# A change to a kernel

A Trainium2 kernel in Tile. Each change is traced through the code before it is run; then its result is given, and at the end why.

## The kernel

This version passes the check below. Lines that stand in the diff are not repeated here, as marked.

~~~python
from contextlib import ExitStack
import concourse.bass as bass
import concourse.tile as tile
from concourse import mybir
from concourse.masks import make_identity
from concourse._compat import with_exitstack
F32 = mybir.dt.float32
I32 = mybir.dt.int32
AF = mybir.ActivationFunctionType
ALU = mybir.AluOpType
AX = mybir.AxisListType
PSUM = bass.MemoryType.PSUM
P = 128
NEG = -1.0e30
EPS = 1e-5
@with_exitstack
def kernel_body(ctx: ExitStack, tc: tile.TileContext, a: dict, out: bass.AP):
    nc = tc.nc
    NB, S, D = a["x"].shape
    assert S == P
    T = NB * S
    KD = D // P
    H, HD = 16, 16
    HH = H // KD
    VW = HD + 2
    GB = 4
    NG = NB // GB
    GT = GB * S
    E0, F0 = a["L0_ffn_W2"].shape[0], a["L0_ffn_W2"].shape[1]
# ... lines 30 to 37 stand in the diff
    ps_t = ctx.enter_context(tc.tile_pool(name="ps_t", bufs=2, space=PSUM))
    ps_o = ctx.enter_context(tc.tile_pool(name="ps_o", bufs=2, space=PSUM))
    def psum_a(name):
        return ps_a.tile([P, 2, 512], F32, tag="a", name=name)
    def psum_t(name):
        return ps_t.tile([P, 512], F32, tag="t", name=name)
# ... lines 44 to 83 stand in the diff
        load_w("L1_ffn_router_w", E1, nc.gpsimd),
    ]
    router_b = load_row("L1_ffn_router_b", E1, nc.gpsimd)
# ... lines 87 to 94 stand in the diff
    nc.gpsimd.memset(expo, -0.5)
    causal = const.tile([P, P], F32, name="causal")
    nc.gpsimd.memset(causal, 0.0)
    nc.gpsimd.affine_select(
        out=causal, in_=causal, compare_op=ALU.is_ge, fill=NEG,
        base=0, pattern=[[-1, P]], channel_multiplier=1,
    )
    heads = const.tile([P, HH], F32, name="heads")
    nc.gpsimd.memset(heads, 1.0)
    nc.gpsimd.affine_select(
        out=heads, in_=heads, compare_op=ALU.is_ge, fill=0.0,
        base=0, pattern=[[-HD, HH]], channel_multiplier=1,
    )
    nc.gpsimd.affine_select(
        out=heads, in_=heads, compare_op=ALU.is_ge, fill=0.0,
        base=HD - 1, pattern=[[HD, HH]], channel_multiplier=-1,
    )
    rank = const.tile([P, E0], F32, name="rank")
    nc.gpsimd.iota(
# ... lines 114 to 126 stand in the diff
            nc.vector.bn_stats(st[:, i, :], x_sb[:, g * GB + i, :])
            nc.vector.bn_aggr(mv[:, i, :], st[:, i, :])
        rstd = small.tile([P, GB], F32, tag="rstd", name=f"rstd_{name}")
        nc.gpsimd.tensor_scalar(rstd, mv[:, :, 1], EPS, None, ALU.add)
        nc.gpsimd.tensor_tensor(rstd, rstd, expo, ALU.pow)
# ... lines 132 to 138 stand in the diff
                    ALU.subtract, ALU.mult,
                )
                for k in range(KD):
                    c = k * 2 + j
                    nc.tensor.transpose(
                        pt[:, c * P : (c + 1) * P], xn[:, k * P : (k + 1) * P], ident
                    )
            nc.scalar.copy(
# ... lines 147 to 153 stand in the diff
            groups = {}
            def prepare(g):
                n = f"{layer}_{g}"
                cT = ap.tile([P, KD, GT], F32, tag="cT", name=f"cT_{n}")
                nc.sync.dma_start(
                    cT,
                    a["ctxT"][:, g * GT : (g + 1) * GT].rearrange("(k p) t -> p k t", p=P),
                )
                if layer == 0 and g + 1 < NG:
                    load_x(g + 1)
                kT = ap.tile([P, KD, GT], F32, tag="kT", name=f"kT_{n}")
                ps = psum_a(f"psk_{n}")
                for m in range(KD):
                    for k in range(KD):
                        nc.tensor.matmul(
                            ps[:, m, :], w["Wk"][:, k, m * P : (m + 1) * P], cT[:, k, :],
                            start=(k == 0), stop=(k == KD - 1),
                        )
                for m in range(KD):
                    nc.scalar.activation(
                        kT[:, m, :], ps[:, m, :], AF.Identity, bias=w["bk"][:, m : m + 1]
                    )
                v = ap.tile([P, GB, H, VW], F32, tag="v", name=f"v_{n}")
                nc.gpsimd.memset(v[:, :, :, HD : HD + 1], 1.0)
                for i in range(GB):
                    ps = psum_o(f"psv_{n}_{i}")
                    for k in range(KD):
                        nc.tensor.matmul(
                            ps[:, :D], cT[:, k, i * P : (i + 1) * P], w["Wv"][:, k, :],
                            start=(k == 0), stop=(k == KD - 1),
                        )
                    nc.vector.tensor_tensor(
                        v[:, i, :, 0:HD],
                        ps[:, :D].rearrange("p (h d) -> p h d", d=HD),
                        w["bv"].rearrange("p (h d) -> p h d", d=HD),
                        ALU.add,
                    )
                nT = ap.tile([P, KD, GT], F32, tag="nT", name=f"nT_{n}")
                norm_T(g, nT, 0, f"q{n}")
                qT = ap.tile([P, KD, GT], F32, tag="qT", name=f"qT_{n}")
                ps = psum_a(f"psq_{n}")
                for m in range(KD):
                    for k in range(KD):
                        nc.tensor.matmul(
                            ps[:, m, :], w["Wq"][:, k, m * P : (m + 1) * P], nT[:, k, :],
                            start=(k == 0), stop=(k == KD - 1),
                        )
                for m in range(KD):
                    nc.vector.tensor_scalar(
                        qT[:, m, :], ps[:, m, :], w["bq"][:, m : m + 1], None, ALU.add
                    )
                groups[g] = (qT, kT, v)
            def scores(b, m):
# ... lines 207 to 213 stand in the diff
                    heads.unsqueeze(2).broadcast_to([P, HH, P]),
                    ALU.mult,
                )
                ps = psum_a(f"pss_{n}")
                kdf = kd.rearrange("p h k -> p (h k)")
                for j in range(2):
                    nc.tensor.matmul(
                        ps[:, j, :], qT[:, m, cols], kdf[:, j * 512 : (j + 1) * 512],
# ... lines 222 to 228 stand in the diff
                    )
                    s = p
                mx = small.tile([P, HH], F32, tag="mx", name=f"mx_{n}")
                nc.vector.tensor_reduce(mx, s, AX.X, ALU.max)
                nc.vector.tensor_tensor(
                    p, s, mx.unsqueeze(2).broadcast_to([P, HH, P]), ALU.subtract
                )
                scale = QK_SCALE if layer == 0 else qscale[:, b : b + 1]
                nc.scalar.activation(p, p, AF.Exp, scale=scale)
                return p
            av = {}
            def values(b, m, p):
                n = f"{layer}_{b}_{m}"
                v = groups[b // GB][2]
                if m == 0:
                    av[b] = psum_o(f"pso_{n}")
                o = av[b]
                for j in range(2):
# ... lines 247 to 253 stand in the diff
                        nc.tensor.matmul(
                            o[:, h * VW : h * VW + HD + 1],
                            pT[:, i * P : (i + 1) * P],
                            v[:, b % GB, h, 0 : HD + 1],
                            start=True, stop=True,
                        )
            def finish(b):
                n = f"{layer}_{b}"
                o = av.pop(b)[:, : H * VW].rearrange("p (h d) -> p h d", d=VW)
                rs = small.tile([P, H], F32, tag="rs", name=f"rs_{n}")
                nc.vector.reciprocal(rs, o[:, :, HD])
                osb = ap.tile([P, H, HD], F32, tag="osb", name=f"osb_{n}")
                nc.vector.tensor_tensor(
                    osb, o[:, :, 0:HD], rs.unsqueeze(2).broadcast_to([P, H, HD]), ALU.mult
                )
                of = osb.rearrange("p h d -> p (h d)")
                pt = psum_t(f"ot_{n}")
                for k in range(KD):
                    nc.tensor.transpose(
                        pt[:, k * P : (k + 1) * P], of[:, k * P : (k + 1) * P], ident
                    )
                oT = ap.tile([P, D], F32, tag="oT", name=f"oT_{n}")
                nc.scalar.copy(oT, pt[:, :D])
                py = psum_o(f"py_{n}")
                for k in range(KD):
                    nc.tensor.matmul(
                        py[:, :D], oT[:, k * P : (k + 1) * P], w["Wo"][:, k, :],
                        start=(k == 0), stop=(k == KD - 1),
                    )
                y = ap.tile([P, D], F32, tag="y", name=f"y_{n}")
                nc.vector.tensor_tensor(y, py[:, :D], w["bo"], ALU.add)
                nc.vector.scalar_tensor_tensor(
# ... lines 286 to 298 stand in the diff
                src = ps[:, : GB * E].rearrange("p (b e) -> p b e", e=E)
                if layer == 0:
                    nc.vector.tensor_copy(dst, src)
                else:
# ... lines 303 to 308 stand in the diff
                todo.setdefault(u, []).append((fn, args))
            prepare(0)
            u = 0
            while u < len(units) or todo:
                if u < len(units):
                    b, m = units[u]
                    if u % (GB * KD) == GB * KD - 3 and b // GB + 1 < NG:
                        prepare(b // GB + 1)
                    later(u + 1, values, b, m, scores(b, m))
                    if m == KD - 1:
                        later(u + 2, finish, b)
                        if b % GB == GB - 1:
                            later(u + 4, route, b // GB)
# ... lines 322 to 340 stand in the diff
            if i == 0:
                cur = tmp("rest")
                nc.vector.scalar_tensor_tensor(cur, hot, NEG, sc, ALU.mult, ALU.add)
        return found
    def combine(cg, found, gates, layer, E, name):
        shape = [P, NB, E]
        (h1, _), (h2, _) = found
        for h, gate in zip((h1, h2), gates):
# ... lines 349 to 358 stand in the diff
    nc.vector.tensor_reduce(mx0, lg0, AX.X, ALU.max)
    nc.vector.tensor_tensor(lg0, lg0, mx0.unsqueeze(2).broadcast_to(shape0), ALU.subtract)
    nc.scalar.activation(lg0, lg0, AF.Exp)
    sm0 = small.tile([P, NB], F32, name="sm0", bufs=1)
    nc.vector.tensor_reduce(sm0, lg0, AX.X, ALU.add)
    nc.vector.reciprocal(sm0, sm0)
    nc.vector.tensor_tensor(lg0, lg0, sm0.unsqueeze(2).broadcast_to(shape0), ALU.mult)
    found0 = top2(lg0, E0, "r0")
    combine(cg0, found0, [m for _, m in found0], 0, E0, "r0")
    with tc.tile_pool(name="f0", bufs=3) as fp:
        def up0(e, tb, w1, nch):
            hT = fp.tile([P, 2, GT], F32, tag="hT", name=f"h0_{e}_{tb}")
            for c in range(nch):
                ps = psum_a(f"pu0_{e}_{tb}_{c}")
                for j in range(2):
                    col = (j * nch + c) * P
                    for k in range(KD):
                        nc.tensor.matmul(
                            ps[:, j, :], w1[:, k, col : col + P],
                            xnT[:, k, tb * GT : (tb + 1) * GT],
                            start=(k == 0), stop=(k == KD - 1),
                        )
                sg = fp.tile([P, GT], F32, tag="sg", name=f"sg_{e}_{tb}_{c}")
                nc.scalar.activation(sg, ps[:, 1, :], AF.Silu)
                nc.vector.tensor_tensor(hT[:, c, :], ps[:, 0, :], sg, ALU.mult)
            return hT
        def down0(e, tb, hT, w2, nch):
            for i in range(0, GB, 2):
                po = psum_o(f"po0_{e}_{tb}_{i}")
                for j in range(2):
                    for c in range(nch):
                        nc.tensor.matmul(
                            po[:, j * D : (j + 1) * D],
                            hT[:, c, (i + j) * P : (i + j + 1) * P],
                            w2[:, c, :],
                            start=(c == 0), stop=(c == nch - 1),
                        )
                for j in range(2):
                    t = tb * GB + i + j
                    gate = tgf[:, 0:1] if e < 0 else cg0[:, t, e : e + 1]
                    nc.vector.scalar_tensor_tensor(
                        x_sb[:, t, :], po[:, j * D : (j + 1) * D], gate, x_sb[:, t, :],
                        ALU.mult, ALU.add,
                    )
        pending = None
        for e in range(-1, E0):
            if e < 0:
                w1, w2, nch = ws1, ws2, 2
            else:
                w1 = w0p.tile([P, KD, 2 * F0], F32, tag="w1", name=f"w01_{e}")
                nc.sync.dma_start(w1, a["L0_ffn_W1"][e].rearrange("(k p) f -> p k f", p=P))
                w2 = w0p.tile([P, 1, D], F32, tag="w2", name=f"w02_{e}")
                nc.sync.dma_start(w2[:, 0, :], a["L0_ffn_W2"][e])
                nch = 1
            for tb in range(NG):
                hT = up0(e, tb, w1, nch)
                if pending is not None:
# ... lines 416 to 507 stand in the diff
    a = {k: v for k, v in n.items() if k not in ("ctx_1024", "mask_BxS_ik0")}
    d = n["x"].shape[-1]
    a["ctxT"] = n["ctx_1024"].reshape(-1, d).T
    a["mask"] = n["mask_BxS_ik0"].T
    for layer in range(2):
        for s in ("q", "k"):
            a[f"L{layer}_xattn_b{s}"] = n[f"L{layer}_xattn_b{s}"].reshape(-1, P).T
    for s in ("q", "k", "v", "o"):
        a[f"L1_xattn_W{s}"] = n[f"L1_xattn_W{s}"].T
    a["L0_ffn_Wg"] = n["L0_ffn_Wg"].T
    a["L1_ffn_b1"] = n["L1_ffn_b1"].reshape(-1, P).T
    return {k: np.ascontiguousarray(v) for k, v in a.items()}
def kernel(**inputs):
    import numpy as _np
    import concourse.bacc as _bacc
    import concourse.tile as _tile
    from concourse import mybir as _mybir
    from concourse.bass_utils import run_bass_kernel_spmd as _run
    nc = _bacc.Bacc("TRN2", target_bir_lowering=False, num_devices=1)
    shape = tuple(inputs["x"].shape)
    arrays, args = {}, {}
    for name, v in _laid_out(inputs).items():
        arrays[f"in_{name}_dram"] = v
        args[name] = nc.dram_tensor(
            f"in_{name}_dram", v.shape, _mybir.dt.from_np(v.dtype), kind="ExternalInput"
        ).ap()
    out = nc.dram_tensor(
        "out_0_dram", shape, _mybir.dt.from_np(_np.dtype("float32")), kind="ExternalOutput"
    ).ap()
    with _tile.TileContext(nc) as tc:
        kernel_body(tc, args, out)
    r = _run(nc, [arrays], core_ids=[0])
    return r.results[0]["out_0_dram"]
~~~

## The check

Each version is built for the chip and then run in the instruction-level simulator with its race detector on. The run must end, and the outputs must be finite and agree with the reference within bounds. A version can fail by a data race, a semaphore race, a deadlock, NaN or inf, wrong values, a read of memory that it has not written, or a refusal by the build. The simulator fills memory that was never written with NaN and refuses most reads of bytes that still belong to an earlier tile. Tile gives a tile its slot at its first write; tiles of one tag take their slots in the order in which the code first writes them, while other ready work may be reordered; a deadlock over slots is found when the kernel is built.

## Change 1, to the kernel above

~~~diff
--- before.py
+++ after.py
@@ -30,8 +30,11 @@
     E1, F1 = a["L1_ffn_W1"].shape[0], a["L1_ffn_W1"].shape[2]
     FC1 = F1 // P
     QK_SCALE = 0.25
+    NT1 = 2 * T // P + E1 - 1
+    RW = D + 4
     const = ctx.enter_context(tc.tile_pool(name="const", bufs=1))
     res = ctx.enter_context(tc.tile_pool(name="res", bufs=1))
+    x0p = ExitStack()
     wp = ctx.enter_context(tc.tile_pool(name="wp", bufs=1))
     small = ctx.enter_context(tc.tile_pool(name="small", bufs=3))
     ps_a = ctx.enter_context(tc.tile_pool(name="ps_a", bufs=2, space=PSUM))
@@ -44,40 +47,39 @@
     def psum_o(name):
         return ps_o.tile([P, 512], F32, tag="o", name=name)
     x_sb = res.tile([P, NB, D], F32, name="x_sb")
-    xnT = res.tile([P, KD, T], F32, name="xnT")
+    xnp = x0p.enter_context(tc.tile_pool(name="xnp", bufs=1))
+    xnT = xnp.tile([P, KD, T], F32, name="xnT")
     def load_x(g):
         nc.sync.dma_start(
             x_sb[:, g * GB : (g + 1) * GB, :],
             a["x"][g * GB : (g + 1) * GB].rearrange("b p d -> p b d"),
         )
-    def load_cols(name, shape, engine):
-        t = const.tile(shape, a[name].dtype, name=f"c_{name}")
+    def load_cols(name, shape, engine, pool=None):
+        t = (pool or const).tile(shape, a[name].dtype, name=f"c_{name}")
         engine.dma_start(t, a[name])
         return t
-    def load_row(name, n, engine):
-        t = const.tile([P, n], F32, name=f"r_{name}")
+    def load_row(name, n, engine, pool=None):
+        t = (pool or const).tile([P, n], F32, name=f"r_{name}")
         engine.dma_start(t, a[name].rearrange("(o n) -> o n", o=1).broadcast_to([P, n]))
         return t
-    def load_w(name, n, engine):
-        t = wp.tile([P, KD, n], F32, name=f"w_{name}")
+    def load_w(name, n, engine, pool=None):
+        t = (pool or wp).tile([P, KD, n], F32, name=f"w_{name}")
         engine.dma_start(t, a[name].rearrange("(k p) n -> p k n", p=P))
         return t
     load_x(0)
-    attn_w = []
-    for layer in range(2):
-        eng = nc.scalar if layer == 0 else nc.gpsimd
+    def load_attn(layer, eng, pool):
         pre = f"L{layer}_xattn_"
         w = {}
         for s in ("k", "q", "v", "o"):
-            w["W" + s] = load_w(pre + "W" + s, D, eng)
+            w["W" + s] = load_w(pre + "W" + s, D, eng, pool)
             if s in ("k", "q"):
-                w["b" + s] = load_cols(pre + "b" + s, [P, KD], eng)
+                w["b" + s] = load_cols(pre + "b" + s, [P, KD], eng, pool)
             else:
-                w["b" + s] = load_row(pre + "b" + s, D, eng)
-        attn_w.append(w)
-        if layer == 0:
-            gx = load_row("g_xattn", 2, eng)
-            gf = load_row("g_ffn", 2, eng)
+                w["b" + s] = load_row(pre + "b" + s, D, eng, pool)
+        return w
+    attn_w = [load_attn(0, nc.scalar, xnp)]
+    gx = load_row("g_xattn", 2, nc.scalar)
+    gf = load_row("g_ffn", 2, nc.scalar)
     mask_i = load_cols("mask", [P, NB], nc.gpsimd)
     router_w = [
         load_w("L0_ffn_Wg", E0, nc.gpsimd),
@@ -87,8 +89,8 @@
     b1_sb = load_cols("L1_ffn_b1", [P, E1 * FC1], nc.gpsimd)
     b2_sb = const.tile([E1, D], F32, name="b2_sb")
     nc.gpsimd.dma_start(b2_sb, a["L1_ffn_b2"])
-    ws1 = load_w("L0_ffn_Ws1", 2 * D, nc.gpsimd)
-    ws2 = load_w("L0_ffn_Ws2", D, nc.gpsimd)
+    ws1 = load_w("L0_ffn_Ws1", 2 * D, nc.gpsimd, xnp)
+    ws2 = load_w("L0_ffn_Ws2", D, nc.gpsimd, xnp)
     ident = const.tile([P, P], F32, name="ident")
     make_identity(nc, ident)
     expo = const.tile([P, GB], F32, name="expo")
@@ -114,13 +116,51 @@
         rank, pattern=[[-1, E0]], base=E0, channel_multiplier=0,
         allow_small_or_imprecise_dtypes=True,
     )
+    tri = const.tile([P, P], F32, name="tri")
+    nc.gpsimd.memset(tri, 1.0)
+    nc.gpsimd.affine_select(
+        out=tri, in_=tri, compare_op=ALU.is_gt, fill=0.0,
+        base=0, pattern=[[1, P]], channel_multiplier=-1,
+    )
+    ones = const.tile([P, P], F32, name="ones")
+    nc.gpsimd.memset(ones, 1.0)
+    pidx = const.tile([P, 1], F32, name="pidx")
+    nc.gpsimd.iota(
+        pidx, pattern=[[0, 1]], base=0, channel_multiplier=1,
+        allow_small_or_imprecise_dtypes=True,
+    )
+    spare = const.tile([P, 1], I32, name="spare")
+    nc.gpsimd.iota(spare, pattern=[[0, 1]], base=T, channel_multiplier=1)
+    tokid = const.tile([P, NB], I32, name="tokid")
+    nc.gpsimd.iota(tokid, pattern=[[S, NB]], base=0, channel_multiplier=1)
+    eidx = const.tile([P, E1], F32, name="eidx")
+    nc.gpsimd.iota(
+        eidx, pattern=[[1, E1]], base=0, channel_multiplier=0,
+        allow_small_or_imprecise_dtypes=True,
+    )
+    ebase = const.tile([P, E1], F32, name="ebase")
+    nc.gpsimd.iota(
+        ebase, pattern=[[T, E1]], base=0, channel_multiplier=0,
+        allow_small_or_imprecise_dtypes=True,
+    )
+    iidx = const.tile([P, NT1], F32, name="iidx")
+    nc.gpsimd.iota(
+        iidx, pattern=[[1, NT1]], base=0, channel_multiplier=0,
+        allow_small_or_imprecise_dtypes=True,
+    )
+    low = const.tile([P, E1, E1], F32, name="low")
+    nc.gpsimd.memset(low, 1.0)
+    nc.gpsimd.affine_select(
+        out=low, in_=low, compare_op=ALU.is_ge, fill=0.0,
+        base=0, pattern=[[1, E1], [-1, E1]], channel_multiplier=0,
+    )
     tgx = const.tile([P, 2], F32, name="tgx")
     nc.scalar.activation(tgx, gx, AF.Tanh)
     tgf = const.tile([P, 2], F32, name="tgf")
     nc.scalar.activation(tgf, gf, AF.Tanh)
     qscale = const.tile([P, NB], F32, name="qscale")
     nc.vector.tensor_scalar(qscale, mask_i, 0.0, QK_SCALE, ALU.not_equal, ALU.mult)
-    def norm_T(g, dst, off, name):
+    def norm_T(g, dst, off, name, rows=None):
         st = small.tile([P, GB, 6], F32, tag="st", name=f"st_{name}")
         mv = small.tile([P, GB, 2], F32, tag="mv", name=f"mv_{name}")
         for i in range(GB):
@@ -132,7 +172,10 @@
         for i in range(0, GB, 2):
             pt = psum_t(f"nt_{name}_{i}")
             for j in range(2):
-                xn = small.tile([P, D], F32, tag="xn", name=f"xn_{name}_{i + j}")
+                if rows is None:
+                    xn = small.tile([P, D], F32, tag="xn", name=f"xn_{name}_{i + j}")
+                else:
+                    xn = rows[:, i + j, :D]
                 nc.vector.tensor_scalar(
                     xn, x_sb[:, g * GB + i + j, :],
                     mv[:, i + j, 0:1], rstd[:, i + j : i + j + 1],
@@ -147,7 +190,7 @@
                 dst[:, :, off + i * P : off + (i + 2) * P],
                 pt.rearrange("p (k t) -> p k t", k=KD),
             )
-    def attention(layer, logits, E):
+    def attention(layer, logits, E, dispatch=None):
         w = attn_w[layer]
         rw = router_w[layer]
         with tc.tile_pool(name=f"at{layer}", bufs=2) as ap:
@@ -207,7 +250,7 @@
                 n = f"{layer}_{b}_{m}"
                 qT, kT, _ = groups[b // GB]
                 cols = slice((b % GB) * P, (b % GB + 1) * P)
-                kd = ap.tile([P, HH, P], F32, tag="kd", name=f"kd_{n}", bufs=3)
+                kd = ap.tile([P, HH, P], F32, tag="kd", name=f"kd_{n}", bufs=3 - layer)
                 nc.gpsimd.tensor_tensor(
                     kd,
                     kT[:, m, cols].unsqueeze(1).broadcast_to([P, HH, P]),
@@ -222,7 +265,7 @@
                         start=True, stop=True,
                     )
                 s = ps.rearrange("p j (h k) -> p (j h) k", k=P)
-                p = ap.tile([P, HH, P], F32, tag="p", name=f"p_{n}", bufs=4)
+                p = ap.tile([P, HH, P], F32, tag="p", name=f"p_{n}", bufs=4 - layer)
                 if layer == 0:
                     nc.vector.tensor_tensor(
                         p, s, causal.unsqueeze(1).broadcast_to([P, HH, P]), ALU.add
@@ -247,7 +290,7 @@
                     pt = psum_t(f"pt_{n}_{j}")
                     for i in range(4):
                         nc.tensor.transpose(pt[:, i * P : (i + 1) * P], p[:, j * 4 + i, :], ident)
-                    pT = ap.tile([P, 512], F32, tag="pT", name=f"pT_{n}_{j}", bufs=4)
+                    pT = ap.tile([P, 512], F32, tag="pT", name=f"pT_{n}_{j}", bufs=4 - layer)
                     nc.scalar.copy(pT, pt)
                     for i in range(4):
                         h = m * HH + j * 4 + i
@@ -286,13 +329,19 @@
                     x_sb[:, b, :], y, tgx[:, layer : layer + 1], x_sb[:, b, :], ALU.mult, ALU.add
                 )
             def route(g):
-                norm_T(g, xnT, g * GT, f"f{layer}_{g}")
+                rows = None
+                if dispatch is None:
+                    xnT_g, t0 = xnT, g * GT
+                else:
+                    rows = rowp.tile([P, GB, RW], F32, tag="rows", name=f"rows_{g}")
+                    xnT_g, t0 = ap.tile([P, KD, GT], F32, tag="nT", name=f"xg_{g}"), 0
+                norm_T(g, xnT_g, t0, f"f{layer}_{g}", rows)
                 ps = psum_o(f"pr_{layer}_{g}")
                 for i in range(GB):
-                    t = g * GT + i * P
+                    t = t0 + i * P
                     for k in range(KD):
                         nc.tensor.matmul(
-                            ps[:, i * E : (i + 1) * E], xnT[:, k, t : t + P], rw[:, k, :],
+                            ps[:, i * E : (i + 1) * E], xnT_g[:, k, t : t + P], rw[:, k, :],
                             start=(k == 0), stop=(k == KD - 1),
                         )
                 dst = logits[:, g * GB : (g + 1) * GB, :]
@@ -303,6 +352,8 @@
                     nc.vector.tensor_tensor(
                         dst, src, router_b.unsqueeze(1).broadcast_to([P, GB, E]), ALU.add
                     )
+                if dispatch is not None:
+                    dispatch(g, dst, rows)
             units = [(b, m) for b in range(NB) for m in range(KD)]
             todo = {}
             def later(u, fn, *args):
@@ -322,19 +373,19 @@
                 for fn, args in todo.pop(u, []):
                     fn(*args)
                 u += 1
-    def top2(sc, E, name):
-        shape = [P, NB, E]
+    def top2(sc, E, name, nb=NB):
+        shape = [P, nb, E]
         def tmp(tag, shp=shape):
             return small.tile(shp, F32, tag=f"{tag}{len(shp)}", name=f"{tag}_{name}", bufs=2)
         rk = rank[:, E0 - E :].unsqueeze(1).broadcast_to(shape)
         cur, found = sc, []
         for i in range(2):
-            m = tmp(f"m{i}", [P, NB])
+            m = tmp(f"m{i}", [P, nb])
             nc.vector.tensor_reduce(m, cur, AX.X, ALU.max)
             hot = tmp(f"hot{i}")
             nc.vector.tensor_tensor(hot, cur, m.unsqueeze(2).broadcast_to(shape), ALU.is_equal)
             nc.vector.tensor_tensor(hot, hot, rk, ALU.mult)
-            first = tmp("first", [P, NB])
+            first = tmp("first", [P, nb])
             nc.vector.tensor_reduce(first, hot, AX.X, ALU.max)
             nc.vector.tensor_tensor(hot, hot, first.unsqueeze(2).broadcast_to(shape), ALU.is_equal)
             found.append((hot, m))
@@ -349,10 +400,21 @@
             nc.vector.tensor_tensor(h, h, gate.unsqueeze(2).broadcast_to(shape), ALU.mult)
         nc.vector.tensor_tensor(h1, h1, h2, ALU.add)
         nc.vector.tensor_scalar(cg, h1, tgf[:, layer : layer + 1], None, ALU.mult)
-    w0p = ctx.enter_context(tc.tile_pool(name="w0p", bufs=4))
-    w1p = ctx.enter_context(tc.tile_pool(name="w1p", bufs=2))
+    w0p = x0p.enter_context(tc.tile_pool(name="w0p", bufs=4))
     lg0 = res.tile([P, NB, E0], F32, name="lg0")
     attention(0, lg0, E0)
+    w1p = ctx.enter_context(tc.tile_pool(name="w1p", bufs=1, side="right"))
+    wa1p = ExitStack()
+    attn_w.append(
+        load_attn(1, nc.gpsimd, wa1p.enter_context(tc.tile_pool(name="wa1", bufs=1, side="right")))
+    )
+    WE = KD * F1
+    w1_sb = w1p.tile([P, E1 * WE], F32, name="w1_sb")
+    for e in range(E1):
+        nc.sync.dma_start(
+            w1_sb[:, e * WE : (e + 1) * WE].rearrange("p (k f) -> p k f", k=KD),
+            a["L1_ffn_W1"][e].rearrange("(k p) f -> p k f", p=P),
+        )
     cg0 = res.tile([P, NB, E0], F32, name="cg0")
     shape0 = [P, NB, E0]
     mx0 = small.tile([P, NB], F32, name="mx0", bufs=1)
@@ -416,92 +478,239 @@
                     down0(*pending)
                 pending = (e, tb, hT, w2, nch)
         down0(*pending)
+    x0p.close()
+    xs = tc.dram_tile([E1 * T, RW], F32, name="xs")
+    xacc = tc.dram_tile([T + P, D], F32, name="xacc")
+    rowp = ctx.enter_context(tc.tile_pool(name="rowp", bufs=2))
+    cnt = res.tile([P, NB + 1, E1], F32, name="cnt")
+    nc.vector.memset(cnt[:, 0, :], 0.0)
+    cg1 = res.tile([P, NB, E1], F32, name="cg1")
     lg1 = res.tile([P, NB, E1], F32, name="lg1")
-    attention(1, lg1, E1)
-    cg1 = res.tile([P, NB, E1], F32, name="cg1")
-    found1 = top2(lg1, E1, "r1")
-    (_, s1), (_, s2) = found1
-    ex = small.tile([P, NB], F32, name="ex1", bufs=1)
-    nc.vector.tensor_tensor(ex, s2, s1, ALU.subtract)
-    nc.scalar.activation(ex, ex, AF.Exp)
-    g1 = small.tile([P, NB], F32, name="g11", bufs=1)
-    nc.vector.tensor_scalar(g1, ex, 1.0, None, ALU.add)
-    nc.vector.reciprocal(g1, g1)
-    nc.vector.tensor_tensor(ex, ex, g1, ALU.mult)
-    combine(cg1, found1, [g1, ex], 1, E1, "r1")
-    with tc.tile_pool(name="f1", bufs=2) as fp:
-        def up1(e, tb, w1):
-            hT = fp.tile([P, FC1, GT], F32, tag="hT", name=f"h1_{e}_{tb}")
-            for f in range(0, FC1, 2):
-                ps = psum_a(f"pu1_{e}_{tb}_{f}")
-                for j in range(2):
-                    for k in range(KD):
-                        nc.tensor.matmul(
-                            ps[:, j, :], w1[:, k, (f + j) * P : (f + j + 1) * P],
-                            xnT[:, k, tb * GT : (tb + 1) * GT],
-                            start=(k == 0), stop=(k == KD - 1),
-                        )
-                bias = b1_sb[:, e * FC1 + f : e * FC1 + f + 2]
-                nc.scalar.activation(hT[:, f, :], ps[:, 0, :], AF.Relu, bias=bias[:, 0:1])
-                nc.vector.tensor_scalar(
-                    hT[:, f + 1, :], ps[:, 1, :], bias[:, 1:2], 0.0, ALU.add, ALU.max
-                )
-            return hT
-        def down1(e, tb, hT, w2):
-            for i in range(0, GB, 2):
-                po = psum_o(f"po1_{e}_{tb}_{i}")
-                for j in range(2):
-                    for c in range(FC1):
-                        nc.tensor.matmul(
-                            po[:, j * D : (j + 1) * D],
-                            hT[:, c, (i + j) * P : (i + j + 1) * P],
-                            w2[:, c, :],
-                            start=(c == 0), stop=(c == FC1 - 1),
-                        )
-                for j in range(2):
-                    t = tb * GB + i + j
-                    nc.vector.scalar_tensor_tensor(
-                        x_sb[:, t, :], po[:, j * D : (j + 1) * D], cg1[:, t, e : e + 1],
-                        x_sb[:, t, :], ALU.mult, ALU.add,
-                    )
-            if e == E1 - 1:
-                nc.sync.dma_start(
-                    out[tb * GB : (tb + 1) * GB].rearrange("b p d -> p b d"),
-                    x_sb[:, tb * GB : (tb + 1) * GB, :],
-                )
-        def output_bias(g):
-            pt = psum_t(f"ct_{g}")
-            for i in range(GB):
-                nc.tensor.transpose(pt[:E1, i * P : (i + 1) * P], cg1[:, g * GB + i, :], ident)
-            cT = fp.tile([E1, GT], F32, tag="cgT", name=f"cgT_{g}")
-            nc.scalar.copy(cT, pt[:E1, :])
-            for i in range(0, GB, 2):
-                po = psum_o(f"pb_{g}_{i}")
-                for j in range(2):
-                    nc.tensor.matmul(
-                        po[:, j * D : (j + 1) * D],
-                        cT[:, (i + j) * P : (i + j + 1) * P], b2_sb,
-                        start=True, stop=True,
-                    )
-                nc.vector.tensor_tensor(
-                    x_sb[:, g * GB + i : g * GB + i + 2, :],
-                    po.rearrange("p (j d) -> p j d", d=D),
-                    x_sb[:, g * GB + i : g * GB + i + 2, :], ALU.add,
-                )
-        pending = None
-        for e in range(E1):
-            w1 = w1p.tile([P, KD, F1], F32, tag="w1", name=f"w11_{e}")
-            nc.sync.dma_start(w1, a["L1_ffn_W1"][e].rearrange("(k p) f -> p k f", p=P))
-            w2 = w1p.tile([P, FC1, D], F32, tag="w2", name=f"w12_{e}")
-            nc.sync.dma_start(w2, a["L1_ffn_W2"][e].rearrange("(c p) d -> p c d", p=P))
-            for tb in range(NG):
-                hT = up1(e, tb, w1)
-                if pending is not None:
-                    down1(*pending)
-                if e == 1:
-                    output_bias(tb)
-                pending = (e, tb, hT, w2)
-        down1(*pending)
+    def send(g, sc, rows):
+        shape = [P, GB, E1]
+        bc = lambda t: t.unsqueeze(2).broadcast_to(shape)
+        row = lambda t: t.unsqueeze(1).broadcast_to(shape)
+        def tmp(tag, shp, dt=F32):
+            return small.tile(shp, dt, tag=tag, name=f"{tag}_{g}", bufs=2)
+        (h1, s1), (h2, s2) = top2(sc, E1, f"r1_{g}", GB)
+        ex = tmp("ex", [P, GB])
+        nc.vector.tensor_tensor(ex, s2, s1, ALU.subtract)
+        nc.scalar.activation(ex, ex, AF.Exp)
+        g1 = tmp("g1", [P, GB])
+        nc.vector.tensor_scalar(g1, ex, 1.0, None, ALU.add)
+        nc.vector.reciprocal(g1, g1)
+        nc.vector.tensor_scalar(g1, g1, tgf[:, 1:2], None, ALU.mult)
+        nc.vector.tensor_copy(rows[:, :, D + 2], g1)
+        nc.vector.tensor_tensor(rows[:, :, D + 3], ex, g1, ALU.mult)
+        nc.vector.tensor_copy(rows[:, :, D].bitcast(I32), tokid[:, g * GB : (g + 1) * GB])
+        m = tmp("m", shape)
+        nc.vector.tensor_tensor(m, h1, h2, ALU.add)
+        ps = psum_o(f"rank_{g}")
+        n = GB * E1
+        mf = m.rearrange("p b e -> p (b e)")
+        nc.tensor.matmul(ps[:, :n], tri, mf, start=True, stop=True)
+        nc.tensor.matmul(ps[:, n : 2 * n], ones, mf, start=True, stop=True)
+        for i in range(GB):
+            b = g * GB + i
+            nc.vector.tensor_tensor(
+                cnt[:, b + 1, :], cnt[:, b, :], ps[:, n + i * E1 : n + (i + 1) * E1], ALU.add
+            )
+        at = tmp("at", shape)
+        nc.vector.tensor_tensor(
+            at, ps[:, :n].rearrange("p (b e) -> p b e", e=E1),
+            cnt[:, g * GB : (g + 1) * GB, :], ALU.add,
+        )
+        nc.vector.tensor_tensor(at, at, row(ebase), ALU.add)
+        pick = tmp("pick", shape)
+        to = tmp("to", [P, 2, GB])
+        for c, h in enumerate((h1, h2)):
+            nc.vector.tensor_tensor(pick, at, h, ALU.mult)
+            nc.vector.tensor_reduce(to[:, c, :], pick, AX.X, ALU.add)
+        toi = tmp("toi", [P, 2, GB], I32)
+        nc.vector.tensor_copy(toi, to)
+        nc.vector.tensor_tensor(pick, h1, row(eidx), ALU.mult)
+        nc.vector.tensor_reduce(rows[:, :, D + 1], pick, AX.X, ALU.add)
+        for i in range(GB):
+            for c in range(2):
+                ins = nc.gpsimd.indirect_dma_start(
+                    out=xs, out_offset=bass.IndirectOffsetOnAxis(ap=toi[:, c, i : i + 1], axis=0),
+                    in_=rows[:, i, :], in_offset=None,
+                )
+                tc.declare_no_dep(ins.ins, group="sent", reason="rows are distinct")
+                tc.add_to_no_dep_group("sent", ins.ins)
+        nc.vector.tensor_tensor(h1, h1, bc(rows[:, :, D + 2]), ALU.mult)
+        nc.vector.tensor_tensor(h2, h2, bc(rows[:, :, D + 3]), ALU.mult)
+        nc.vector.tensor_tensor(cg1[:, g * GB : (g + 1) * GB, :], h1, h2, ALU.add)
+    attention(1, lg1, E1, send)
+    wa1p.close()
+    nE = cnt[:, NB, :]
+    fp = ctx.enter_context(tc.tile_pool(name="f1", bufs=2))
+    w2p = ctx.enter_context(tc.tile_pool(name="w2p", bufs=1, side="right"))
+    w2_sb = []
+    for c in range(FC1):
+        t = w2p.tile([P, E1, D], F32, name=f"w2_sb{c}")
+        nc.sync.dma_start(t, a["L1_ffn_W2"][:, c * P : (c + 1) * P, :].rearrange("e p d -> p e d"))
+        w2_sb.append(t.rearrange("p e d -> p (e d)"))
+    shape = [P, NT1, E1]
+    full = fp.tile([P, E1], F32, name="full", bufs=1)
+    fulli = fp.tile([P, E1], I32, name="fulli", bufs=1)
+    nc.vector.tensor_scalar(full, nE, float(P - 1), None, ALU.add)
+    nc.vector.tensor_copy(fulli, full)
+    nc.vector.tensor_scalar(fulli, fulli, 7, None, ALU.arith_shift_right)
+    nc.vector.tensor_copy(full, fulli)
+    lo = fp.tile([P, E1, E1], F32, name="lo", bufs=1)
+    nc.vector.tensor_tensor(lo, low, full.unsqueeze(1).broadcast_to([P, E1, E1]), ALU.mult)
+    end = fp.tile([P, E1], F32, name="end", bufs=1)
+    nc.vector.tensor_reduce(end, lo, AX.X, ALU.add)
+    hot = fp.tile([P, NT1, E1], F32, name="hot", bufs=1)
+    big = fp.tile([P, NT1, E1], F32, name="big", bufs=1)
+    et = fp.tile([P, NT1], F32, name="et", bufs=1)
+    bi = lambda t: t.unsqueeze(2).broadcast_to(shape)
+    be = lambda t: t.unsqueeze(1).broadcast_to(shape)
+    nc.vector.tensor_tensor(big, bi(iidx), be(end), ALU.is_ge)
+    nc.vector.tensor_reduce(et, big, AX.X, ALU.add)
+    nc.vector.tensor_scalar(et, et, float(E1 - 1), None, ALU.min)
+    nc.vector.tensor_tensor(hot, bi(et), be(eidx), ALU.is_equal)
+    st = fp.tile([P, E1], F32, name="st128", bufs=1)
+    nc.vector.tensor_tensor(st, end, full, ALU.subtract)
+    nc.vector.tensor_scalar(st, st, float(P), None, ALU.mult)
+    ra = fp.tile([P, E1], F32, name="ra", bufs=1)
+    nc.vector.tensor_tensor(ra, ebase, st, ALU.subtract)
+    rl = fp.tile([P, E1], F32, name="rl", bufs=1)
+    nc.vector.tensor_tensor(rl, nE, st, ALU.add)
+    i128 = fp.tile([P, NT1], F32, name="i128", bufs=1)
+    nc.vector.tensor_scalar(i128, iidx, float(P), None, ALU.mult)
+    frow = fp.tile([P, NT1], F32, name="frow", bufs=1)
+    nc.vector.tensor_tensor(big, hot, be(ra), ALU.mult)
+    nc.vector.tensor_reduce(frow, big, AX.X, ALU.add)
+    nc.vector.tensor_tensor(frow, frow, i128, ALU.add)
+    nc.vector.tensor_scalar(frow, frow, float(E1 * T - P), None, ALU.min)
+    frow_i = fp.tile([P, NT1], I32, name="frow_i", bufs=1)
+    nc.vector.tensor_copy(frow_i, frow)
+    ecol_i = fp.tile([P, NT1], I32, name="ecol_i", bufs=1)
+    nc.vector.tensor_scalar(ecol_i, et, float(WE), None, ALU.mult)
+    lim = fp.tile([P, NT1], F32, name="lim", bufs=1)
+    nc.vector.tensor_tensor(big, hot, be(rl), ALU.mult)
+    nc.vector.tensor_reduce(lim, big, AX.X, ALU.add)
+    nc.vector.tensor_tensor(lim, lim, i128, ALU.subtract)
+    valid = fp.tile([P, NT1], I32, name="valid", bufs=1)
+    nc.vector.tensor_scalar(valid, lim, pidx, None, ALU.is_gt)
+    bT = fp.tile([P, FC1, NT1], F32, name="bT", bufs=1)
+    b1v = b1_sb.rearrange("p (e c) -> p c e", c=FC1)
+    for c in range(FC1):
+        big = fp.tile([P, NT1, E1], F32, tag="bb", name=f"bb_{c}")
+        nc.vector.tensor_tensor(big, hot, be(b1v[:, c, :]), ALU.mult)
+        nc.vector.tensor_reduce(bT[:, c, :], big, AX.X, ALU.add)
+    for g in range(NG):
+        pt = psum_t(f"ct_{g}")
+        for i in range(GB):
+            nc.tensor.transpose(pt[:E1, i * P : (i + 1) * P], cg1[:, g * GB + i, :], ident)
+        cT = fp.tile([E1, GT], F32, tag="cgT", name=f"cgT_{g}")
+        nc.scalar.copy(cT, pt[:E1, :])
+        for i in range(0, GB, 2):
+            po = psum_o(f"pb_{g}_{i}")
+            for j in range(2):
+                nc.tensor.matmul(
+                    po[:, j * D : (j + 1) * D],
+                    cT[:, (i + j) * P : (i + j + 1) * P], b2_sb,
+                    start=True, stop=True,
+                )
+            nc.vector.tensor_tensor(
+                x_sb[:, g * GB + i : g * GB + i + 2, :],
+                po.rearrange("p (j d) -> p j d", d=D),
+                x_sb[:, g * GB + i : g * GB + i + 2, :], ALU.add,
+            )
+        nc.scalar.dma_start(
+            xacc[g * GT : (g + 1) * GT, :].rearrange("(b p) d -> p b d", p=P),
+            x_sb[:, g * GB : (g + 1) * GB, :],
+        )
+    BECAUSE = "made on the chip from counts, and held to the table's ends there"
+    def fetch(i):
+        at = nc.values_load(
+            frow_i[0:1, i : i + 1], engines=[mybir.EngineType.SP],
+            min_val=0, max_val=E1 * T - P, skip_runtime_bounds_check_because=BECAUSE,
+        )
+        xg = fp.tile([P, RW], F32, tag="xg", name=f"xg_{i}", bufs=4)
+        nc.sync.dma_start(xg, xs[bass.ds(at, P), :])
+        return xg
+    def up1(i, xg):
+        ids = fp.tile([P, 1], I32, tag="ids", name=f"ids_{i}", bufs=4)
+        nc.vector.tensor_copy(ids, spare)
+        nc.vector.copy_predicated(ids, valid[:, i : i + 1], xg[:, D : D + 1].bitcast(I32))
+        first = fp.tile([P, 1], I32, tag="first", name=f"first_{i}", bufs=4)
+        nc.vector.tensor_scalar(first, xg[:, D + 1 : D + 2], et[:, i : i + 1], None, ALU.is_equal)
+        nc.vector.copy_predicated(
+            xg[:, D + 3 : D + 4], first, xg[:, D + 2 : D + 3]
+        )
+        pt = psum_t(f"xt_{i}")
+        for k in range(KD):
+            nc.tensor.transpose(pt[:, k * P : (k + 1) * P], xg[:, k * P : (k + 1) * P], ident)
+        xT = fp.tile([P, D], F32, tag="xT", name=f"xT_{i}")
+        nc.vector.tensor_copy(xT, pt[:, :D])
+        at = nc.values_load(
+            ecol_i[0:1, i : i + 1], engines=[mybir.EngineType.PE],
+            min_val=0, max_val=(E1 - 1) * WE, skip_runtime_bounds_check_because=BECAUSE,
+        )
+        ps = psum_a(f"pu1_{i}")
+        for k in range(KD):
+            for j in range(2):
+                nc.tensor.matmul(
+                    ps[:, j, :], xT[:, k * P : (k + 1) * P],
+                    w1_sb[:, bass.ds(at + (k * F1 + j * 512), 512)],
+                    start=(k == 0), stop=(k == KD - 1),
+                )
+        h = fp.tile([P, F1], F32, tag="h", name=f"h_{i}")
+        nc.scalar.copy(h[:, :512], ps[:, 0, :])
+        nc.vector.tensor_copy(h[:, 512:], ps[:, 1, :])
+        return i, xg, ids, h
+    def turn1(i, xg, ids, h):
+        hT = fp.tile([P, FC1, P], F32, tag="hT", name=f"hT_{i}")
+        for j in range(0, FC1, 4):
+            pt = psum_t(f"ht_{i}_{j}")
+            for c in range(4):
+                nc.tensor.transpose(
+                    pt[:, c * P : (c + 1) * P], h[:, (j + c) * P : (j + c + 1) * P], ident
+                )
+            for c in range(4):
+                bias = bT[:, j + c, i : i + 1]
+                if c % 2 == 0:
+                    nc.scalar.activation(
+                        hT[:, j + c, :], pt[:, c * P : (c + 1) * P], AF.Relu, bias=bias
+                    )
+                else:
+                    nc.vector.tensor_scalar(
+                        hT[:, j + c, :], pt[:, c * P : (c + 1) * P], bias, 0.0, ALU.add, ALU.max
+                    )
+        return i, xg, ids, hT
+    def down1(i, xg, ids, hT):
+        at = nc.values_load(
+            ecol_i[0:1, i : i + 1], engines=[mybir.EngineType.PE],
+            min_val=0, max_val=(E1 - 1) * WE, skip_runtime_bounds_check_because=BECAUSE,
+        )
+        e256 = nc.snap(at >> 3)
+        po = psum_o(f"po1_{i}")
+        for c in range(FC1):
+            nc.tensor.matmul(
+                po[:, :D], hT[:, c, :], w2_sb[c][:, bass.ds(e256, D)],
+                start=(c == 0), stop=(c == FC1 - 1),
+            )
+        y = fp.tile([P, D], F32, tag="y", name=f"y_{i}")
+        nc.scalar.activation(y, po[:, :D], AF.Copy, scale=xg[:, D + 3 : D + 4])
+        nc.gpsimd.indirect_dma_start(
+            out=xacc, out_offset=bass.IndirectOffsetOnAxis(ap=ids, axis=0),
+            in_=y, in_offset=None, compute_op=ALU.add,
+        )
+    got = [fetch(0), fetch(1)]
+    ups, turned = None, None
+    for i in range(NT1 + 2):
+        if i + 2 < NT1:
+            got.append(fetch(i + 2))
+        u = up1(i, got.pop(0)) if i < NT1 else None
+        t = turn1(*ups) if ups is not None else None
+        if turned is not None:
+            down1(*turned)
+        ups, turned = u, t
+    nc.sync.dma_start(out.rearrange("b p d -> (b p) d"), xacc[:T, :])
 def _laid_out(i):
     import numpy as np
     n = {k: np.asarray(v) for k, v in i.items()}
~~~

### Trace

**Step 1, the diff in order.**
- Head: `NT1`, `RW = D + 4`, an `x0p` stack.
- Loads: `xnT`, layer 0 attention weights, `ws1` and `ws2` move to pool `xnp`; loaders gain `pool`.
- Constants: `tri`, `ones`, `pidx`, `spare`, `tokid`, `eidx`, `ebase`, `iidx`, `low`.
- `norm_T`: optional `rows` as destination of the normalised rows.
- `attention`: `dispatch`; in layer 1 `kd` has 2 slots, `p` 3, `pT` 3.
- `route`: layer 1 uses a `rows` tile and an `nT`-tag tile.
- `top2`: size `nb`.
- Pools: `w0p` in `x0p`; `w1p` and `wa1` on the right; `w1_sb` holds all experts.
- Layer 1: DRAM tiles `xs` and `xacc`, scatter in `send`, table arithmetic, a tile loop `fetch/up1/turn1/down1`, output copied from `xacc`.

**Step 2, pool order.** SBUF pools open as const, res, wp, small, then `xnp`, `w0p`. `x0p.close()` pops `w0p`, then `xnp`, the top two on the left. On the right `w1p`, `wa1` open, `wa1p.close()` pops `wa1`, then `w2p` opens. Both sides are last in, first out. `attn_w.append(...)` stands before `attention(1, ...)`. E1 is not printed, so a space total cannot be formed.

**Step 3, names and tags.** Do the eight `w2_sb{c}` tiles share one slot? The passing `load_w` makes several simultaneously live tiles from one variable `t` in a one-slot pool, separated by `name`; the new tiles are separated likewise. `rowp`, `cnt` and `xs` exist before `send` runs.

**Step 4, dimensions.** `at >> 3` must equal e·D, so WE = 8D. `KD = D // P`, `H, HD = 16, 16` and 512-column slices give D = 256, KD = 2; the two halves `h[:, :512]` and `h[:, 512:]` give F1 = 1024, WE = 2048, FC1 = 8. 2048e >> 3 = 256e, correct. The greatest w1 column end is (E1-1)·2048 + 1024 + 512 + 512 = E1·2048, inside the tile.

**Step 5, ranking.** `tri` keeps 1 where j - p > 0, so `tri.T @ m` counts earlier partitions. `ones` gives block totals, and `cnt[:, b + 1]` adds them to `cnt[:, b]`, starting from the memset zero. `at` is cnt + rank + e·T, distinct for every pair. Both matmuls share a bank at disjoint columns; the second start clears bits, while the first group is already complete, and the Trainium skill's PSUM page says a first matmul clears bits, not data. Values survive.

**Step 6, PSUM slots in `route`.** At the odd unit where `route` runs, `av[b+1]` is live. `pr` takes the other `o` slot and is evacuated by the `dst` add; `rank_` then takes that slot. `prepare` already passes four `psv` tiles beside a live `av`, so no rotation onto `av` is needed.

**Step 7, slots in the last loop.** At i = 2, `fetch(4)` is written before `down1(0)`. Tiles xg_0 to xg_3 fill four slots, and xg_4 needs xg_0's. Does a cycle form? xg_0 is last read by `activation(y, ..., scale=xg[:, D + 3 : D + 4])` in `down1(0)`, which depends on hT_0 and w2, never on xg_4. The DMA waits on SP while ACT and PE advance, so there is no cycle. `ids` has three live against four slots; `h` and `hT` two against two.

**Step 8, tile table.** `low` is 1 for i >= j, so `end` is the inclusive sum of ceil(nE/128). `et` counts ends at or below i. `frow` = e·T + 128(i - start). The last real block start is at most e·T + T - 128, within the clamp. For surplus tiles et = E1-1 and lim <= 0, so `valid` is 0. NT1 = 2T/128 + E1 - 1 bounds the sum of ceilings. These integers are far below 2^24.

**Step 9, scatter-add duplicates.** Token ids within one expert are distinct; invalid rows take `spare` = T + p, also distinct and inside `xacc`'s T + P rows. Successive adds carry no `declare_no_dep`, so tracked order stays. The DMA page's warning about repeated indices is met.

**Step 10, unordered scatters into `xs`.** `declare_no_dep(... group="sent")` removes order among the scatters. Their rows are distinct by step 5, so bytes never meet. The later `xs[bass.ds(at, P), :]` is outside the group. How the group is recorded for that reader is not printed; no fault can be claimed.

**Step 11, who writes the rows that `fetch` reads?** `xs` has E1·T rows and is written only by the scatters: 2T rows in all, expert e getting its first nE rows. No memset or other DMA writes `xs`. `fetch` always reads 128 rows. Take nE = 300: the blocks cover 0..127, 128..255, 256..383; rows 300..383 of the third were never written. Unless all counts are multiples of 128, some tail is read. The sum of ceilings can reach NT1 only at a worst case, so surplus tiles usually exist too, reading the clamped final block of the last expert.

**Step 12, does predication keep the fill away?** `copy_predicated(ids, valid, ...)` protects the index, so bad rows go to T + p and not to `out`. It does not clean the payload. `transpose(pt..., xg[:, k * P ...], ident)` reads the whole 128 rows, including NaN. If the transpose moves data, NaN remains in the invalid tokens' columns of xT; the matmul gives NaN only in those output rows; `nc.scalar.copy(h[:, :512], ps[:, 0, :])` carries it; `y` is NaN there, with a NaN `scale` too. Valid rows then stay clean. If the transpose is evaluated as a product with the identity, NaN·0 spreads to every token of the block and reaches `out`. Either way NaN is on the way.

**Step 13, the spare rows of `xacc`.** Only `xacc[g * GT : (g + 1) * GT, :]` is written, rows 0..T-1. The accumulate at T + p reads its destination, also never written. `out` copies `xacc[:T]`, which avoids these rows. This is a second use of fill.

**Step 14, weighing.** Routing, slots and indices hold. The remaining fault is the read of unwritten rows of `xs`, above all in partial blocks: it depends on no schedule, only on the counts. The first sign should be a DMA load of fill into `xg`, then NaN through vector, PE and scalar instructions. A pass would need the check to tolerate NaN confined to discarded rows, with line `xacc[:T, :]` closing it. The forecast is NaN on the way, with a bare unwritten-read report as the nearest alternative.

Verdict before the run: it produces NaN or inf (chance of passing: 40 in 100).

### Result

The version produced NaN or inf.

~~~text
NonfiniteError: xs_3411 has 22100 nan elements, 66.40625%
~~~

## Trying a fix

Step 11 holds, and step 13 for `xacc`. The message's 22100 NaN elements at 66.40625% make 33280 elements, or 128 rows of `RW` = 260; 85 of those rows of `xs` were unwritten. Both DRAM tiles need finite fill before the scatters; masking after `fetch` would come too late.

~~~diff
--- before.py
+++ after.py
@@ -483,4 +483,11 @@
     xacc = tc.dram_tile([T + P, D], F32, name="xacc")
     rowp = ctx.enter_context(tc.tile_pool(name="rowp", bufs=2))
+    zero = rowp.tile([P, GB, RW], F32, tag="rows", name="rows_zero")
+    nc.vector.memset(zero, 0.0)
+    for z in range(E1 * NG):
+        nc.sync.dma_start(
+            xs[z * GT : (z + 1) * GT, :].rearrange("(b p) d -> p b d", p=P), zero
+        )
+    nc.sync.dma_start(xacc[T : T + P, :], zero[:, 0, :D])
     cnt = res.tile([P, NB + 1, E1], F32, name="cnt")
     nc.vector.memset(cnt[:, 0, :], 0.0)
~~~

E1·NG blocks of GT rows cover all E1·T rows of `xs`, and one more transfer covers the spare rows of `xacc`. The zero tile borrows a `rows` slot of equal shape, so no space is added; `rows_1` waits for the fill. Padding then gives finite values scaled by zero. The main risk is ordering: the fill lies outside group "sent", but a scatter may depend on it only through another scatter. A second fault in the late loop may also have been hidden. Chance of passing: 77 in 100.

The patched version passed the check.

The run confirms that filling `xs` and the spare rows together clears the check; it was not run on a chip. The patch removes the read of unwritten rows; scatters and `rows_1` wait for the fill. "Both DRAM tiles need finite fill" is unproven for `xacc`: the message names only `xs`, and `xacc[:T, :]` omits the spare rows.

## Why change 1 failed

The check's description decides the case: unwritten memory holds NaN, so the read of `xs` in `fetch` must stay within written bytes. Before the change layer 1 read `xnT`, which `route` filled for every token.

On a chip the tail would hold old HBM contents. `copy_predicated(ids, valid...)` sends those rows to T + p, and `xacc[:T, :]` leaves them out. Harm would need the transpose to multiply non-finite leftovers into neighbouring tokens; not run, so open.

The trace in hindsight. The forecast was right, and step 11 decided it. Its clause that surplus tiles read "the clamped final block of the last expert" is false as a general statement: `frow` is (E1-1)·T + 128(i - start), and the `min` changes it only above E1·T - P. If the last expert has nE = 300, the first surplus read starts 384 rows into its region. The result shows the fill caught at `xs`, so the spreading asked about in step 12 was not needed. The patched version also fills step 13's spare rows. Step 10 rested on unseen handling of the no-dependency group; the patched version passed with the group in place. Step 6 rested on how slots are chosen.

To carry over. When a change packs rows by count into a DRAM buffer and reads it back in fixed 128-row blocks, check who writes the rows past each count; predicating the destination index does not define the payload.
